# A change to a kernel

A Trainium2 kernel in Tile for eight cores. Each change is traced through the code before it is run; then its result is given, and at the end why.

## The inputs

From the reference program:

~~~python
kernel_name = 'mk_prb_d1_jaxref_r4_ee1492'
~~~

The reference program's inputs, by name, type and shape, before any split over the cores:

~~~text
L0_attn_x: bfloat16 [8, 1024, 256]
L0_attn_W1: bfloat16 [256, 1024]
L0_attn_b1: bfloat16 [1024]
L0_attn_W2: bfloat16 [256, 256]
L0_attn_b2: bfloat16 [256]
L0_attn_gamma: bfloat16 [256]
L0_attn_beta: bfloat16 [256]
L0_ffn_ln1_g: bfloat16 [256]
L0_ffn_ln1_b: bfloat16 [256]
L0_ffn_w1: bfloat16 [1024, 256]
L0_ffn_b1: bfloat16 [1024]
L0_ffn_ln2_g: bfloat16 [1024]
L0_ffn_ln2_b: bfloat16 [1024]
L0_ffn_w2: bfloat16 [256, 1024]
L0_ffn_b2: bfloat16 [256]
~~~

## The kernel

This version passes the check below.

~~~python
import concourse.tile as tile
import concourse.bass as bass
from concourse import mybir
from concourse.masks import make_identity
F32 = mybir.dt.float32
BF = mybir.dt.bfloat16
I32 = mybir.dt.int32
ALU = mybir.AluOpType
ACTF = mybir.ActivationFunctionType
AX = mybir.AxisListType
EPS = 1e-5
GROUP = [list(range(8))]
def input_shard_spec():
    return {"L0_attn_x": (("core_a", "core_b", "hbm"), None, None)}
def kernel(tc, ins, outs):
    with tc.manual_schedule(engines={mybir.EngineType.PE, mybir.EngineType.Activation, mybir.EngineType.DVE,
                                    mybir.EngineType.Pool, mybir.EngineType.SP}):
        _kernel(tc, ins, outs)
def _kernel(tc, ins, outs):
    nc = tc.nc
    P = 128
    x_d = ins["L0_attn_x"]
    out_v = outs[0].rearrange("r (p j) d -> p r (j d)", p=P)
    with (
        tc.tile_pool(name="cst", bufs=1) as cst,
        tc.tile_pool(name="wrk", bufs=4) as wrk,
        tc.tile_pool(name="big", bufs=1) as big,
        tc.tile_pool(name="att", bufs=4) as attp,
        tc.tile_pool(name="evr", bufs=2) as evp,
        tc.tile_pool(name="psu", bufs=2, space=bass.MemoryType.PSUM) as psu,
        tc.tile_pool(name="psa", bufs=1, space=bass.MemoryType.PSUM) as psa,
        tc.tile_pool(name="psm", bufs=1, space=bass.MemoryType.PSUM) as psm,
    ):
        def misc(shape, dt=F32):
            return psm.tile(shape, dt, name="misc")
        x_sb = cst.tile([P, 8, 256], BF, name="x_sb")
        xv = x_d[0].rearrange("(p j) d -> p j d", p=P)
        W1_sb = cst.tile([P, 2, 1024], BF, name="W1_sb")
        W1v = ins["L0_attn_W1"].rearrange("(c p) e -> p c e", p=P)
        vo = {}
        off = 0
        for nm in ("L0_attn_gamma", "L0_attn_beta", "L0_ffn_ln1_g",
                   "L0_ffn_ln1_b", "L0_ffn_ln2_g", "L0_ffn_ln2_b", "L0_ffn_b1"):
            vo[nm] = off
            off += ins[nm].shape[0] // P
        vecs = cst.tile([off, P], BF, name="vecs")
        def vload(eng, nm):
            n = ins[nm].shape[0] // P
            eng.dma_start(out=vecs[vo[nm]:vo[nm] + n, :], in_=ins[nm].rearrange("(a b) -> a b", b=P))
        nc.sync.dma_start(out=x_sb[:, 0:2, :], in_=xv[:, 0:2, :])
        nc.scalar.dma_start(out=x_sb[:, 2:4, :], in_=xv[:, 2:4, :])
        nc.sync.dma_start(out=W1_sb[:, :, 512:1024], in_=W1v[:, :, 512:1024])
        b1r = cst.tile([8, P], BF, name="b1r")
        nc.scalar.dma_start(out=b1r[:], in_=ins["L0_attn_b1"].rearrange("(a b) -> a b", b=P))
        bv_pad = cst.tile([P, 256], BF, name="bv_pad")
        nc.vector.memset(bv_pad[:], 0.0)
        ones_bf = cst.tile([P, 512], BF, name="ones_bf")
        nc.vector.memset(ones_bf[:], 1.0)
        nc.sync.dma_start(out=W1_sb[:, :, 256:512], in_=W1v[:, :, 256:512])
        nc.sync.dma_start(out=bv_pad[0:1, :], in_=ins["L0_attn_b1"].rearrange("(a b) -> a b", a=1)[:, 256:512])
        nc.sync.dma_start(out=x_sb[:, 4:8, :], in_=xv[:, 4:8, :])
        for nm in vo:
            vload(nc.sync, nm)
        nc.sync.dma_start(out=W1_sb[:, :, 0:256], in_=W1v[:, :, 0:256])
        w1_sb = cst.tile([P, 8, 256], BF, name="w1_sb")
        nc.sync.dma_start(out=w1_sb[:], in_=ins["L0_ffn_w1"].rearrange("(c p) d -> p c d", p=P))
        w2_sb = cst.tile([P, 2, 1024], BF, name="w2_sb")
        nc.sync.dma_start(out=w2_sb[:], in_=ins["L0_ffn_w2"].rearrange("(c p) h -> p c h", p=P))
        W2_sb = cst.tile([P, 2, 256], BF, name="W2_sb")
        nc.sync.dma_start(out=W2_sb[:], in_=ins["L0_attn_W2"].rearrange("(c p) d -> p c d", p=P))
        b2_bc = cst.tile([P, 2, 256], BF, name="b2_bc")
        for i, nm in enumerate(("L0_attn_b2", "L0_ffn_b2")):
            nc.sync.dma_start(out=b2_bc[:, i, :], in_=ins[nm].rearrange("(a b) -> a b", a=1).to_broadcast([P, 256]))
        dum = cst.tile([P, 1], F32, name="dum")
        epst = cst.tile([P, 1], F32, name="epst")
        nc.vector.memset(epst[:], EPS)
        nc.scalar.activation(dum[:], epst[:], ACTF.Sqrt, scale=1.0)
        mhalf = cst.tile([P, 8], F32, name="mhalf")
        nc.gpsimd.memset(mhalf[:], -0.5)
        ident = cst.tile([P, P], BF, name="ident")
        make_identity(nc, ident[:])
        pidx = cst.tile([P, 1], I32, name="pidx")
        nc.gpsimd.iota(pidx[:], pattern=[[0, 1]], base=0, channel_multiplier=1)
        vpad = cst.tile([P, 8, 2304], BF, name="vpad")
        masks = cst.tile([P, 2], F32, name="masks")
        pbit = cst.tile([P, 1], I32, name="pbit")
        warm = misc([P, 512])
        def warm_up(n):
            for _ in range(n):
                nc.tensor.matmul(warm[:], lhsT=ones_bf[:, 0:P], rhs=ones_bf[:], start=True, stop=True)
        warm_up(8)
        W2c = cst.tile([P, 2, 257], BF, name="W2c")
        W2f = cst.tile([P, 8, 257], BF, name="W2f")
        c256 = cst.tile([P, P], BF, name="c256")
        c1024 = cst.tile([P, P], BF, name="c1024")
        cmean = cst.tile([P, P], F32, name="cmean")
        def vzero(lo, hi):
            nc.gpsimd.memset(vpad[:, lo:hi, :].rearrange("p a b -> p (a b)").bitcast(F32), 0.0)
        def late_consts():
            vzero(0, 4)
            nc.vector.tensor_scalar(pbit[:], pidx[:], 27, 31, op0=ALU.logical_shift_left, op1=ALU.logical_shift_right)
            nc.vector.tensor_copy(masks[:, 1:2], pbit[:])
            nc.vector.tensor_scalar(masks[:, 0:1], masks[:, 1:2], -1.0, 1.0, op0=ALU.mult, op1=ALU.add)
        def later_consts():
            vzero(4, 8)
            nc.gpsimd.memset(c256[:], 1.0 / 256)
            nc.gpsimd.memset(c1024[:], 1.0 / 1024)
            nc.gpsimd.memset(cmean[:], 1.0 / 262144)
            nc.gpsimd.memset(W2c[:, :, 256:257], 1.0)
            nc.gpsimd.memset(W2f[:, :, 256:257], 1.0)
        mv = cst.tile([P, 8, 2], F32, name="mv")
        r1 = cst.tile([P, 8], F32, name="r1")
        r12 = cst.tile([P, 8], F32, name="r12")
        xn = cst.tile([P, 8, 256], BF, name="xn")
        xnT = cst.tile([P, 4, 2, 256], BF, name="xnT")
        b1T = cst.tile([P, 8], F32, name="b1T")
        vT = cst.tile([P, off], F32, name="vT")
        def vcol(nm, i):
            return vT[:, vo[nm] + i: vo[nm] + i + 1]
        def ln_stat(j):
            st = wrk.tile([P, 6], F32, name="bst")
            nc.vector.bn_stats(st[:], x_sb[:, j, :])
            nc.vector.bn_aggr(mv[:, j, :], st[:])
        def ln_r(j0, nj):
            ve = wrk.tile([P, 4], F32, name="ve")
            nc.gpsimd.tensor_scalar(ve[:, 0:nj], mv[:, j0:j0 + nj, 1], EPS, None, op0=ALU.add)
            nc.gpsimd.tensor_tensor(r1[:, j0:j0 + nj], ve[:, 0:nj], mhalf[:, 0:nj], op=ALU.pow)
        def ln_x(j):
            nc.vector.tensor_scalar(xn[:, j, :], x_sb[:, j, :], mv[:, j, 0:1], r1[:, j:j + 1],
                                    op0=ALU.subtract, op1=ALU.mult)
        def ln_r_act(j0, nj):
            sd = wrk.tile([P, 2], F32, name="sd")
            nc.scalar.activation(sd[:], mv[:, j0:j0 + nj, 1], ACTF.Sqrt, bias=epst[:], scale=1.0)
            return sd
        def bn(j):
            st = wrk.tile([P, 6], F32, name="bst")
            nc.vector.bn_stats(st[:], x_sb[:, j, :])
            return st
        def agg(j, st):
            nc.vector.bn_aggr(mv[:, j, :], st[:])
        st0 = bn(0)
        st1 = bn(1)
        agg(0, st0)
        agg(1, st1)
        sd01 = ln_r_act(0, 2)
        st2 = bn(2)
        st3 = bn(3)
        agg(2, st2)
        agg(3, st3)
        sd23 = ln_r_act(2, 2)
        nc.vector.reciprocal(r1[:, 0:2], sd01[:])
        ln_x(0)
        ln_x(1)
        nc.vector.reciprocal(r1[:, 2:4], sd23[:])
        ln_x(2)
        ln_x(3)
        tp0 = psu.tile([P, 3, 1024], BF, name="u")
        tp1 = psa.tile([P, 1024], BF, name="av")
        def tp_pair(jj, tp):
            for j in (2 * jj, 2 * jj + 1):
                for c in range(2):
                    o = (2 * c + j % 2) * P
                    nc.tensor.transpose(tp[:, o:o + P], xn[:, j, c * P:(c + 1) * P], ident[:])
        tp_pair(0, tp0[:, 0, :])
        nc.scalar.activation(xnT[:, 0, :, :].rearrange("p c t -> p (c t)"), tp0[:, 0, 0:512], ACTF.Copy)
        nc.scalar.activation(dum[:], epst[:], ACTF.Silu, scale=1.0)
        warm_up(2)
        tp_pair(1, tp1)
        nc.vector.tensor_copy(xnT[:, 1, :, :].rearrange("p c t -> p (c t)"), tp1[:, 0:512])
        warm_up(2)
        tpb = misc([P, 8], BF)
        nc.tensor.transpose(tpb[:], b1r[:], ident[0:8, 0:8])
        nc.vector.tensor_copy(b1T[:], tpb[:])
        late_consts()
        later_consts()
        qT = cst.tile([P, 2, 1024], BF, name="qT")
        kT = cst.tile([P, 2, 1024], BF, name="kT")
        km = cst.tile([P, 2, 2, 1024], BF, name="km")
        uT = cst.tile([P, 2, 1024], BF, name="uT")
        PROJ = {"q": (qT, 512), "k": (kT, 768), "u": (uT, 0)}
        def proj_unit(*items):
            st = {}
            def S():
                pt = st["pt"] = psu.tile([P, 3, 512], F32, name="u")
                bank = 0
                for it in items:
                    if it[0] == "v":
                        for i in range(4):
                            j = it[1] + i
                            o = pt[:, bank + i // 2, (i % 2) * 256:(i % 2) * 256 + 256]
                            for kc in range(2):
                                nc.tensor.matmul(o, lhsT=xnT[:, j // 2, kc, (j % 2) * P:(j % 2 + 1) * P], rhs=W1_sb[:, kc, 256:512],
                                                 start=kc == 0, stop=False)
                            nc.tensor.matmul(o, lhsT=ones_bf[:, 0:P], rhs=bv_pad[:], start=False, stop=True)
                        bank += 2
                    else:
                        nm, c, hf = it
                        base = PROJ[nm][1]
                        for kc in range(2):
                            nc.tensor.matmul(pt[:, bank, :], lhsT=W1_sb[:, kc, base + c * P: base + (c + 1) * P],
                                             rhs=xnT[:, 2 * hf:2 * hf + 2, kc, :], start=kc == 0, stop=kc == 1)
                        bank += 1
            def A():
                pt = st["pt"]
                bank = 0
                i = 0
                while i < len(items):
                    it = items[i]
                    if it[0] == "v":
                        j0 = it[1]
                        src = pt[:, bank:bank + 2, :].rearrange("p a (b h e) -> p (a b) h e", b=2, e=16)
                        dst = vpad[:, j0:j0 + 4, :].rearrange("p j (h f) -> p j h f", f=144)[:, :, :, 0:16]
                        nc.scalar.activation(dst, src, ACTF.Silu, scale=1.0)
                        bank += 2
                        i += 1
                    else:
                        nm, c, hf = it
                        k = i
                        while k + 1 < len(items) and items[k + 1] == (nm, c, hf + k + 1 - i):
                            k += 1
                        n = k - i + 1
                        dst, base = PROJ[nm]
                        t0, t1 = hf * 512, (hf + n) * 512
                        nc.scalar.activation(dst[:, c, t0:t1], pt[:, bank:bank + n, :].rearrange("p a b -> p (a b)"),
                                             ACTF.Silu, bias=b1T[:, base // P + c:base // P + c + 1], scale=1.0)
                        if nm == "k":
                            for par in range(2):
                                nc.vector.tensor_scalar(km[:, c, par, t0:t1], kT[:, c, t0:t1],
                                                        masks[:, par:par + 1], None, op0=ALU.mult)
                        bank += n
                        i = k + 1
            return (S, A, None, True)
        s12 = cst.tile([P, 4], F32, name="s12")
        wq1 = cst.tile([P, 2, 1024], BF, name="wq1")
        wq2 = cst.tile([P, 8, 256], BF, name="wq2")
        xc = cst.tile([P, 8, 256], F32, name="xc")
        hT = cst.tile([P, 2, 1024], BF, name="hT")
        gT = cst.tile([P, 8, 1024], BF, name="gT")
        F_sb = cst.tile([P, 8, 258], F32, name="F_sb")
        wt1 = cst.tile([P, 8, 256], BF, name="wt1")
        wt2 = cst.tile([P, 2, 1024], BF, name="wt2")
        wg2 = w1_sb
        wga = cst.tile([P, 2, 256], BF, name="wga")
        cv = cst.tile([P, 256], F32, name="cv")
        ghs = cst.tile([P, 4], F32, name="ghs")
        rs = [cst.tile([P, 4], F32, name="rs%d" % i) for i in range(2)]
        thr = cst.tile([P, 4], F32, name="thr")
        def rowsum(w, i, hh):
            nc.vector.tensor_reduce(rs[i][:, hh:hh + 1], w[:, hh * 512:(hh + 1) * 512], axis=AX.X, op=ALU.add,
                                    apply_absolute_value=True)
        def mean_scale(i):
            pm = misc([P, 4])
            nc.tensor.matmul(pm[:], lhsT=cmean[:], rhs=rs[i][:], start=True, stop=True)
            nc.vector.tensor_reduce(s12[:, i:i + 1], pm[:], axis=AX.X, op=ALU.add)
            nc.vector.tensor_scalar(s12[:, i:i + 1], s12[:, i:i + 1], EPS, None, op0=ALU.max)
            nc.vector.tensor_scalar(thr[:, 2 * i:2 * i + 1], s12[:, i:i + 1], 0.5, None, op0=ALU.mult)
            nc.vector.tensor_scalar(thr[:, 2 * i + 1:2 * i + 2], s12[:, i:i + 1], -0.5, None, op0=ALU.mult)
        def ternary(dst, w, i, hh):
            sl = slice(hh * 512, (hh + 1) * 512)
            neg = wrk.tile([P, 512], BF, name="neg")
            nc.vector.tensor_scalar(neg[:], w[:, sl], thr[:, 2 * i + 1:2 * i + 2], None, op0=ALU.is_lt)
            nc.vector.scalar_tensor_tensor(dst[:, sl], w[:, sl], thr[:, 2 * i:2 * i + 1], neg[:],
                                           op0=ALU.is_gt, op1=ALU.subtract)
        def xn2_tile(j):
            t = wrk.tile([P, 256], BF, name="xn2")
            nc.vector.tensor_scalar(t[:], x_sb[:, j, :], mv[:, j, 0:1], r12[:, j:j + 1],
                                    op0=ALU.subtract, op1=ALU.mult)
            return t
        queue = []
        w1f = w1_sb[:].rearrange("p c d -> p (c d)")
        w2f = w2_sb[:].rearrange("p c h -> p (c h)")
        wt1f = wt1[:].rearrange("p c d -> p (c d)")
        wt2f = wt2[:].rearrange("p c h -> p (c h)")
        xn2 = {}
        bb = big.tile([P, 10, P], BF, name="bb")
        def add(pe, dve, fn, *args):
            queue.append((pe, dve, fn, args))
        def gap():
            add(0, 9999, lambda: None)
        def step_bg(busy):
            pe = dve = cnt = 0
            while queue:
                p, d, fn, args = queue[0]
                if p and (busy or cnt):
                    break
                if cnt and dve + d > 1150:
                    break
                queue.pop(0)
                fn(*args)
                pe += p
                dve += d
                cnt += 1
            return pe
        def xnT_half1():
            tp = misc([P, 2, 512], BF)
            for j in range(4, 8):
                for c in range(2):
                    o = (2 * c + j % 2) * P
                    nc.tensor.transpose(tp[:, j // 2 - 2, o:o + P], xn[:, j, c * P:(c + 1) * P], ident[:])
            for qq in range(2):
                nc.vector.tensor_copy(xnT[:, 2 + qq, :, :].rearrange("p c t -> p (c t)"), tp[:, qq, :])
        def vecs_T():
            tpv = misc([P, off], BF)
            nc.tensor.transpose(tpv[:], vecs[:], ident[0:off, 0:off])
            nc.vector.tensor_copy(vT[:], tpv[:])
            for c in range(2):
                nc.gpsimd.tensor_scalar(bb[:, c, :], ones_bf[:, 0:P], vcol("L0_attn_beta", c), None, op0=ALU.mult)
            for hc in range(8):
                nc.gpsimd.tensor_scalar(bb[:, 2 + hc, :], ones_bf[:, 0:P], vcol("L0_ffn_ln2_b", hc), None, op0=ALU.mult)
        def second_norm():
            vv = wrk.tile([P, 8], F32, name="vv")
            nc.gpsimd.tensor_mul(vv[:], r1[:], r1[:])
            nc.gpsimd.tensor_mul(vv[:], vv[:], mv[:, :, 1])
            nc.gpsimd.tensor_scalar(vv[:], vv[:], EPS, None, op0=ALU.add)
            nc.gpsimd.tensor_tensor(vv[:], vv[:], mhalf[:], op=ALU.pow)
            nc.gpsimd.tensor_mul(r12[:], r1[:], vv[:])
        def scale1():
            mean_scale(0)
            for k in range(2):
                nm = ("L0_ffn_ln1_g", "L0_ffn_ln1_b")[k]
                nc.vector.tensor_scalar(ghs[:, 2 * k:2 * k + 2], vT[:, vo[nm]:vo[nm] + 2], s12[:, 0:1], None, op0=ALU.mult)
        def hT_norm(j):
            xn2[j] = xn2_tile(j)
        def hT_make(gidx):
            tp = misc([P, 2, 512], BF)
            for jj in range(4):
                for c in range(2):
                    nc.tensor.transpose(tp[:, c, jj * P:(jj + 1) * P], xn2[4 * gidx + jj][:, c * P:(c + 1) * P], ident[:])
            for c in range(2):
                nc.vector.tensor_scalar(hT[:, c, gidx * 512:(gidx + 1) * 512], tp[:, c, :],
                                        ghs[:, c:c + 1], ghs[:, 2 + c:3 + c], op0=ALU.mult, op1=ALU.add)
        def wq1_make(c):
            tp = misc([P, 1024], BF)
            for hc in range(8):
                nc.tensor.transpose(tp[:, hc * P:(hc + 1) * P], wt1[:, hc, c * P:(c + 1) * P], ident[:])
            nc.vector.tensor_copy(wq1[:, c, :], tp[:])
        def wq2_make(hq):
            tp = misc([P, 4, 256], BF)
            for i in range(4):
                for c in range(2):
                    nc.tensor.transpose(tp[:, i, c * P:(c + 1) * P], wt2[:, c, (4 * hq + i) * P:(4 * hq + i + 1) * P], ident[:])
            nc.vector.tensor_copy(wq2[:, 4 * hq:4 * hq + 4, :], tp[:])
        def wg2_make(h0):
            for hc in range(h0, h0 + 4):
                nc.vector.tensor_scalar(wg2[:, hc, :], wq2[:, hc, :], vcol("L0_ffn_ln2_g", hc), None, op0=ALU.mult)
        def wga_make():
            for c in range(2):
                nc.vector.tensor_scalar(wga[:, c, :], W2_sb[:, c, :], vcol("L0_attn_gamma", c), None, op0=ALU.mult)
            nc.vector.tensor_add(cv[:], b2_bc[:, 0, :], b2_bc[:, 1, :])
        def W2c_make():
            cm = misc([P, 256])
            for c in range(2):
                nc.tensor.matmul(cm[:], lhsT=c256[:], rhs=wga[:, c, :], start=c == 0, stop=c == 1)
            cms = big.tile([P, 256], F32, name="cms")
            nc.vector.tensor_copy(cms[:], cm[:])
            for c in range(2):
                nc.gpsimd.tensor_sub(W2c[:, c, 0:256], wga[:, c, :], cms[:])
        def W2f_make():
            cm = misc([P, 256])
            for hc in range(8):
                nc.tensor.matmul(cm[:], lhsT=c1024[:], rhs=wg2[:, hc, :], start=hc == 0, stop=hc == 7)
            cms = big.tile([P, 256], F32, name="cms2")
            nc.vector.tensor_copy(cms[:], cm[:])
            for hc in range(8):
                nc.gpsimd.tensor_sub(W2f[:, hc, 0:256], wg2[:, hc, :], cms[:])
        def cv_a():
            pa = xn2["pa"] = misc([P, 2, 256])
            for c in range(2):
                nc.tensor.matmul(pa[:, 0, :], lhsT=bb[:, c, :], rhs=W2_sb[:, c, :], start=c == 0, stop=c == 1)
            for hc in range(8):
                nc.tensor.matmul(pa[:, 1, :], lhsT=bb[:, 2 + hc, :], rhs=wq2[:, hc, :], start=hc == 0, stop=hc == 7)
            nc.vector.tensor_add(cv[:], cv[:], pa[:, 0, :])
            nc.vector.scalar_tensor_tensor(cv[:], pa[:, 1, :], s12[:, 1:2], cv[:], op0=ALU.mult, op1=ALU.add)
            for j in range(8):
                nc.gpsimd.tensor_add(xc[:, j, :], x_sb[:, j, :], cv[:])
        def stat2(j):
            ln_stat(j)
            ln_stat(j + 1)
            if j == 6:
                ln_r(4, 4)
        add(0, 1000, stat2, 4)
        add(0, 1000, stat2, 6)
        add(0, 602, rowsum, w1f, 0, 0)
        add(0, 602, rowsum, w1f, 0, 1)
        for j in range(4, 8):
            add(0, 256, ln_x, j)
        add(0, 1, second_norm)
        add(1024, 662, xnT_half1)
        add(0, 602, rowsum, w1f, 0, 2)
        add(0, 602, rowsum, w1f, 0, 3)
        add(40, 106, vecs_T)
        add(512, 800, scale1)
        for hh in range(4):
            add(0, 800, ternary, wt1f, w1f, 0, hh)
            if hh >= 1:
                add(0, 256, hT_norm, hh - 1)
        add(0, 256, hT_norm, 3)
        add(1024, 662, hT_make, 0)
        add(0, 256, hT_norm, 4)
        add(0, 256, hT_norm, 5)
        add(1024, 600, wq1_make, 0)
        add(0, 256, hT_norm, 6)
        add(0, 256, hT_norm, 7)
        add(1024, 600, wq1_make, 1)
        add(1024, 662, hT_make, 1)
        for hh in range(4):
            add(0, 602, rowsum, w2f, 1, hh)
        add(512, 600, mean_scale, 1)
        for hh in range(4):
            add(0, 800, ternary, wt2f, w2f, 1, hh)
        add(0, 700, wga_make)
        add(1024, 600, wq2_make, 0)
        add(1024, 600, wq2_make, 1)
        add(512, 333, W2c_make)
        add(0, 520, wg2_make, 0)
        add(0, 520, wg2_make, 4)
        add(2048, 333, W2f_make)
        add(2560, 800, cv_a)
        def rsqrt_from(dst, S, Q, n, eps, cnt, lo=0, hi=128, last=False):
            m2 = wrk.tile([P, cnt], F32, name="m2%d" % cnt)
            if last:
                nc.scalar.activation(m2[lo:hi], S, ACTF.Square, scale=1.0 / n)
            else:
                nc.vector.scalar_tensor_tensor(m2[lo:hi], S, 1.0 / (n * n), S, op0=ALU.mult, op1=ALU.mult)
            var = wrk.tile([P, cnt], F32, name="var%d" % cnt)
            nc.vector.scalar_tensor_tensor(var[lo:hi], Q, 1.0 / n, m2[lo:hi], op0=ALU.mult, op1=ALU.subtract)
            eng = nc.vector if last else nc.gpsimd
            eng.tensor_scalar(var[lo:hi], var[lo:hi], 0.0, eps, op0=ALU.max, op1=ALU.add)
            if last:
                sd = wrk.tile([P, 1], F32, name="sdt")
                nc.scalar.activation(sd[lo:hi], var[lo:hi], ACTF.Sqrt, scale=1.0)
                nc.vector.reciprocal(dst, sd[lo:hi])
            else:
                nc.gpsimd.tensor_tensor(dst, var[lo:hi], mhalf[lo:hi, 0:cnt], op=ALU.pow)
        rF = cst.tile([P, 8], F32, name="rF")
        def bg_ffn():
            pf = {}
            def part(j, hh):
                if hh == 0:
                    pf[j] = misc([P, 258])
                    gj = gT[:, :, j * P:(j + 1) * P]
                    pf[j, 1] = attp.tile([P, 8, P], BF, name="gsq", bufs=2)
                    nc.vector.tensor_mul(pf[j, 1][:], gj, gj)
                for hc in range(4 * hh, 4 * hh + 4):
                    nc.tensor.matmul(pf[j][:, 0:257], lhsT=gT[:, hc, j * P:(j + 1) * P], rhs=W2f[:, hc, :],
                                     start=hc == 0, stop=hc == 7)
            def sums(j):
                for hc in range(8):
                    nc.tensor.matmul(pf[j][:, 257:258], lhsT=pf[j, 1][:, hc, :], rhs=ones_bf[:, 0:1],
                                     start=hc == 0, stop=hc == 7)
                nc.vector.tensor_copy(F_sb[:, j, :], pf[j][:])
            def factor(j0):
                sl = slice(j0, j0 + 4)
                rr = wrk.tile([P, 4], F32, name="rr")
                rsqrt_from(rr[:], F_sb[:, sl, 256], F_sb[:, sl, 257], 1024, EPS, 4)
                nc.gpsimd.tensor_mul(rF[:, sl], rr[:], s12[:, 1:2].to_broadcast([P, 4]))
            def fold(j):
                nc.vector.scalar_tensor_tensor(xc[:, j, :], F_sb[:, j, 0:256], rF[:, j:j + 1], xc[:, j, :],
                                               op0=ALU.mult, op1=ALU.add)
            for j in range(8):
                add(1028, 600, part, j, 0)
                add(1028, 0, part, j, 1)
                add(1024, 333, sums, j)
                if j % 4 == 3:
                    add(0, 300, factor, j - 3)
                if j == 5:
                    for jj in range(4):
                        add(0, 396, fold, jj)
            gap()
            for jj in range(4, 8):
                add(0, 396, fold, jj)
        zT = cst.tile([P, 2, 1024], BF, name="zT")
        zsq = cst.tile([P, 2, 1024], BF, name="zsq")
        Y_sb = F_sb
        rY = cst.tile([P, 8], F32, name="rY")
        yo = xn
        def y_matmul(py, q0, m, part=None):
            lo = q0 % P
            hi = lo + m
            for c in range(2):
                if part is None or part == c:
                    nc.tensor.matmul(py[lo:hi, 0:257], lhsT=zT[:, c, q0:q0 + m], rhs=W2c[:, c, :], start=c == 0, stop=c == 1)
        def q_matmul(py, q0, m):
            lo = q0 % P
            hi = lo + m
            for c in range(2):
                nc.tensor.matmul(py[lo:hi, 257:258], lhsT=zsq[:, c, q0:q0 + m], rhs=ones_bf[:, 0:1],
                                 start=c == 0, stop=c == 1)
        def bg_out(q0, n):
            m = min(n, P)
            lo = q0 % P
            hi = lo + m
            j0, nj = q0 // P, (n + P - 1) // P
            def ymul(j):
                py = misc([P, 258])
                y_matmul(py, j * P + lo, m)
                q_matmul(py, j * P + lo, m)
                nc.vector.tensor_copy(Y_sb[lo:hi, j, :], py[lo:hi, :])
            def factor():
                sl = slice(j0, j0 + nj)
                rsqrt_from(rY[lo:hi, sl], Y_sb[lo:hi, sl, 256], Y_sb[lo:hi, sl, 257], 256, EPS * 2.0 ** 20, nj, lo=lo, hi=hi)
            def fin(j):
                nc.vector.scalar_tensor_tensor(yo[lo:hi, j, :], Y_sb[lo:hi, j, 0:256], rY[lo:hi, j:j + 1], xc[lo:hi, j, :],
                                               op0=ALU.mult, op1=ALU.add)
            for j in range(j0, j0 + nj):
                add(800, 333, ymul, j)
            add(0, 300, factor)
            gap()
            for j in range(j0, j0 + nj):
                add(0, 396, fin, j)
                if nj == 1 or (j - j0) % 2 == 1:
                    add(0, 0, gather, j - min(1, nj - 1), min(2, nj), lo, hi)
        tail = {}
        def tail_pre(q0, m):
            py = tail["py"] = misc([P, 258])
            y_matmul(py, q0, m, 0)
        def tail_out(q0, m):
            j, lo, hi = q0 // P, q0 % P, q0 % P + m
            py = tail["py"]
            y_matmul(py, q0, m, 1)
            q_matmul(py, q0, m)
            rsqrt_from(rY[lo:hi, j:j + 1], py[lo:hi, 256:257], py[lo:hi, 257:258], 256, EPS * 2.0 ** 20, 1, lo=lo, hi=hi, last=True)
            nc.vector.scalar_tensor_tensor(yo[lo:hi, j, :], py[lo:hi, 0:256], rY[lo:hi, j:j + 1], xc[lo:hi, j, :],
                                           op0=ALU.mult, op1=ALU.add)
            gather(j, 1, lo, hi)
        def gather(j0, nj, lo, hi):
            ev = evp.tile([P, 8, nj * 256], BF, name="ev%d_%d" % (nj, lo), bufs=nj)
            src = yo[lo:hi, j0:j0 + nj, :].rearrange("p j d -> p (j d)")
            with tc.collective(replica_groups=GROUP, shared_outs=[ev[lo:hi]], sems=1) as cc:
                (recv,) = cc.sems
                cc.remote_dma_broadcast_einops(ev[lo:hi], src, remote_sem=recv, repeat="R p f -> S p R f")
                cc.wait_inc(recv, 16, acquire=[ev[lo:hi]])
            nc.sync.dma_start(out=out_v[lo:hi, :, j0 * 256:(j0 + nj) * 256], in_=ev[lo:hi])
        def att_unit(blocks):
            st = {}
            def S():
                ut = st["ut"] = psu.tile([P, 3, 512], F32, name="u")
                for ki in range(max(512 // b["n"] for b in blocks)):
                    for i, b in enumerate(blocks):
                        n = b["n"]
                        if ki >= 512 // n:
                            continue
                        c, g, par = b["c"], b["g"], b["par"]
                        kt = b["kt0"] + ki
                        nc.tensor.matmul(ut[:, i, ki * n:(ki + 1) * n],
                                         lhsT=km[32 * g:32 * g + 32, c, par, kt * P:(kt + 1) * P],
                                         rhs=qT[32 * g:32 * g + 32, c, b["q0"]:b["q0"] + n],
                                         start=True, stop=True)
            def A():
                nb = len(blocks)
                at = st["at"] = attp.tile([P, 3, 512], BF, name="at")
                nc.scalar.activation(at[:, 0:nb, :].rearrange("p a b -> p (a b)"),
                                     st["ut"][:, 0:nb, :].rearrange("p a b -> p (a b)"), ACTF.Silu, scale=1.0)
            def V(part, tiled):
                at = st["at"]
                s0 = blocks[0]["sec"]
                mine = [(i, b) for i, b in enumerate(blocks) if (b["sec"] is s0) == (part == 0)]
                if not mine:
                    return
                sec = mine[0][1]["sec"]
                if sec["av"] is None:
                    sec["av"] = psa.tile([P, 512], F32, name="av")
                    tiled = False
                n = sec["n"]
                nk = 512 // n
                order = [(ki, i, b) for ki in range(nk) for i, b in mine]
                for ki, i, b in order:
                    hh = 2 * b["g"] + b["par"]
                    base = b["c"] * 1152 + hh * P
                    lo, hi = (32 * b["g"], 32 * b["g"] + 32) if tiled and sec["left"] > 1 else (0, P)
                    nc.tensor.matmul(sec["av"][lo:hi, 0:n], lhsT=vpad[:, b["kt0"] + ki, base + lo:base + hi],
                                     rhs=at[:, i, ki * n:(ki + 1) * n],
                                     start=sec["left"] == 64, stop=sec["left"] == 1)
                    sec["left"] -= 1
                if sec["left"] == 0:
                    sec["done"](sec)
            return (S, A, V)
        pend = []
        units = []
        def flush():
            if pend:
                units.append(att_unit(list(pend)))
                pend.clear()
        def section(q0, n, c, specials=None, last=False):
            nk = 512 // n
            def done(sec):
                nc.vector.tensor_mul(zT[:, c, q0:q0 + n], sec["av"][:, 0:n], uT[:, c, q0:q0 + n])
                nc.vector.tensor_mul(zsq[:, c, q0:q0 + n], zT[:, c, q0:q0 + n], zT[:, c, q0:q0 + n])
                if c == 1:
                    if last:
                        tail_out(q0, n)
                    else:
                        bg_out(q0, n)
            sec = {"av": None, "left": 64, "done": done, "n": n}
            cnt = 0
            for ktg in range(8 // nk):
                for par in range(2):
                    for g in range(4):
                        if specials and cnt in specials:
                            for sp in specials[cnt]:
                                units.append(sp)
                        pend.append(dict(c=c, g=g, par=par, kt0=ktg * nk, q0=q0, n=n, sec=sec))
                        cnt += 1
                        if len(pend) == 3:
                            flush()
        def gelu_units():
            blks = [(hc, hf) for hf in range(2) for hc in range(8)]
            us = []
            for i0 in range(0, 16, 3):
                bs = blks[i0:i0 + 3]
                def mk(bs):
                    st = {}
                    def S():
                        pt = st["pt"] = psu.tile([P, 3, 512], F32, name="u")
                        for i, (hc, hf) in enumerate(bs):
                            for kc in range(2):
                                nc.tensor.matmul(pt[:, i, :], lhsT=wq1[:, kc, hc * P:(hc + 1) * P],
                                                 rhs=hT[:, kc, hf * 512:(hf + 1) * 512], start=kc == 0, stop=kc == 1)
                    def A():
                        for i, (hc, hf) in enumerate(bs):
                            g = gT[:, hc, hf * 512:(hf + 1) * 512]
                            nc.scalar.activation(g, st["pt"][:, i, :], ACTF.Gelu, bias=vcol("L0_ffn_b1", hc), scale=1.0)
                    return (S, A, None, True)
                us.append(mk(bs))
            def start_ffn(part, tiled):
                if part == 0:
                    bg_ffn()
            us[-1] = (us[-1][0], us[-1][1], start_ffn, True)
            return us
        kq = proj_unit(("k", 0, 0), ("q", 0, 0))
        section(0, 512, 0, {
            27: [proj_unit(("k", 0, 1), ("v", 4))],
            42: [proj_unit(("k", 1, 0), ("k", 1, 1))],
            48: [proj_unit(("q", 1, 0), ("u", 0, 0), ("u", 0, 1))],
            54: [proj_unit(("u", 1, 0), ("u", 1, 1))],
        })
        section(0, 512, 1, {15: gelu_units()})
        section(512, 256, 0, {0: [proj_unit(("q", 0, 1), ("q", 1, 1))]})
        section(512, 256, 1)
        section(768, 128, 0)
        section(768, 128, 1)
        section(896, 64, 0)
        section(896, 64, 1)
        section(960, 64, 0)
        section(960, 64, 1, last=True)
        flush()
        def v_bank(pool_tile, j0):
            for i in range(2):
                o = pool_tile[:, i * 256:(i + 1) * 256]
                for kc in range(2):
                    nc.tensor.matmul(o, lhsT=xnT[:, j0 // 2, kc, i * P:(i + 1) * P], rhs=W1_sb[:, kc, 256:512],
                                     start=kc == 0, stop=False)
                nc.tensor.matmul(o, lhsT=ones_bf[:, 0:P], rhs=bv_pad[:], start=False, stop=True)
        def v_evac(pool_tile, j0):
            src = pool_tile[:].rearrange("p (b h e) -> p b h e", b=2, e=16)
            dst = vpad[:, j0:j0 + 2, :].rearrange("p j (h f) -> p j h f", f=144)[:, :, :, 0:16]
            nc.scalar.activation(dst, src, ACTF.Silu, scale=1.0)
        kq[0]()
        kq[1]()
        vm = misc([P, 512])
        v_bank(vm, 0)
        v_evac(vm, 0)
        units[0][0]()
        va = psa.tile([P, 512], F32, name="av")
        v_bank(va, 2)
        n = len(units)
        for i in range(n):
            units[i][1]()
            if i == 0:
                v_evac(va, 2)
            if i + 1 < n:
                units[i + 1][0]()
            busy = i + 1 < n and len(units[i + 1]) > 3
            cost = step_bg(busy)
            tiled = busy or cost >= 300
            if i >= 2 and units[i - 2][2]:
                units[i - 2][2](1, tiled)
            if i >= 1 and units[i - 1][2]:
                units[i - 1][2](0, tiled)
        while queue:
            step_bg(False)
        tail_pre(960, 64)
        units[-2][2](1, False)
        units[-1][2](0, False)
        units[-1][2](1, False)
~~~

## The check

Each version is built for the chip and then run in the instruction-level simulator with its race detector on. The run must end, and the outputs must be finite and agree with the reference within bounds. A version can fail by a data race, a semaphore race, a deadlock, NaN or inf, wrong values, a read of memory that it has not written, or a refusal by the build. The simulator fills memory that was never written with NaN and refuses most reads of bytes that still belong to an earlier tile. Tile gives a tile its slot at its first write; tiles of one tag take their slots in the order in which the code first writes them, while other ready work may be reordered; a deadlock over slots is found when the kernel is built.

## Change 1, to the kernel above

~~~diff
--- before.py
+++ after.py
@@ -75,12 +75,12 @@
         epst = cst.tile([P, 1], F32, name="epst")
         nc.vector.memset(epst[:], EPS)
         nc.scalar.activation(dum[:], epst[:], ACTF.Sqrt, scale=1.0)
+        pidx = cst.tile([P, 1], I32, name="pidx")
+        nc.gpsimd.iota(pidx[:], pattern=[[0, 1]], base=0, channel_multiplier=1)
         mhalf = cst.tile([P, 8], F32, name="mhalf")
         nc.gpsimd.memset(mhalf[:], -0.5)
         ident = cst.tile([P, P], BF, name="ident")
         make_identity(nc, ident[:])
-        pidx = cst.tile([P, 1], I32, name="pidx")
-        nc.gpsimd.iota(pidx[:], pattern=[[0, 1]], base=0, channel_multiplier=1)
         vpad = cst.tile([P, 8, 2304], BF, name="vpad")
         masks = cst.tile([P, 2], F32, name="masks")
         pbit = cst.tile([P, 1], I32, name="pbit")
@@ -88,7 +88,7 @@
         def warm_up(n):
             for _ in range(n):
                 nc.tensor.matmul(warm[:], lhsT=ones_bf[:, 0:P], rhs=ones_bf[:], start=True, stop=True)
-        warm_up(8)
+        warm_up(7)
         W2c = cst.tile([P, 2, 257], BF, name="W2c")
         W2f = cst.tile([P, 8, 257], BF, name="W2f")
         c256 = cst.tile([P, P], BF, name="c256")
@@ -97,10 +97,12 @@
         def vzero(lo, hi):
             nc.gpsimd.memset(vpad[:, lo:hi, :].rearrange("p a b -> p (a b)").bitcast(F32), 0.0)
         def late_consts():
-            vzero(0, 4)
             nc.vector.tensor_scalar(pbit[:], pidx[:], 27, 31, op0=ALU.logical_shift_left, op1=ALU.logical_shift_right)
             nc.vector.tensor_copy(masks[:, 1:2], pbit[:])
             nc.vector.tensor_scalar(masks[:, 0:1], masks[:, 1:2], -1.0, 1.0, op0=ALU.mult, op1=ALU.add)
+        late_consts()
+        vzero(0, 2)
+        vzero(2, 4)
         def later_consts():
             vzero(4, 8)
             nc.gpsimd.memset(c256[:], 1.0 / 256)
@@ -143,92 +145,83 @@
         agg(0, st0)
         agg(1, st1)
         sd01 = ln_r_act(0, 2)
+        nc.scalar.activation(dum[:], epst[:], ACTF.Silu, scale=1.0)
         st2 = bn(2)
-        st3 = bn(3)
-        agg(2, st2)
-        agg(3, st3)
-        sd23 = ln_r_act(2, 2)
         nc.vector.reciprocal(r1[:, 0:2], sd01[:])
+        tpb = misc([P, 8], BF)
+        nc.tensor.transpose(tpb[:], b1r[:], ident[0:8, 0:8])
         ln_x(0)
         ln_x(1)
-        nc.vector.reciprocal(r1[:, 2:4], sd23[:])
-        ln_x(2)
-        ln_x(3)
-        tp0 = psu.tile([P, 3, 1024], BF, name="u")
-        tp1 = psa.tile([P, 1024], BF, name="av")
+        nc.vector.tensor_copy(b1T[:], tpb[:])
         def tp_pair(jj, tp):
             for j in (2 * jj, 2 * jj + 1):
                 for c in range(2):
                     o = (2 * c + j % 2) * P
                     nc.tensor.transpose(tp[:, o:o + P], xn[:, j, c * P:(c + 1) * P], ident[:])
-        tp_pair(0, tp0[:, 0, :])
-        nc.scalar.activation(xnT[:, 0, :, :].rearrange("p c t -> p (c t)"), tp0[:, 0, 0:512], ACTF.Copy)
-        nc.scalar.activation(dum[:], epst[:], ACTF.Silu, scale=1.0)
-        warm_up(2)
-        tp_pair(1, tp1)
-        nc.vector.tensor_copy(xnT[:, 1, :, :].rearrange("p c t -> p (c t)"), tp1[:, 0:512])
-        warm_up(2)
-        tpb = misc([P, 8], BF)
-        nc.tensor.transpose(tpb[:], b1r[:], ident[0:8, 0:8])
-        nc.vector.tensor_copy(b1T[:], tpb[:])
-        late_consts()
+        def tp_evac(jj, tp):
+            nc.vector.tensor_copy(xnT[:, jj, :, :].rearrange("p c t -> p (c t)"), tp)
+        tp0 = psa.tile([P, 1024], BF, name="av")
+        tp_pair(0, tp0)
+        tp_evac(0, tp0[:, 0:512])
+        st3 = bn(3)
+        agg(2, st2)
+        agg(3, st3)
+        ln_r(2, 2)
         later_consts()
         qT = cst.tile([P, 2, 1024], BF, name="qT")
         kT = cst.tile([P, 2, 1024], BF, name="kT")
         km = cst.tile([P, 2, 2, 1024], BF, name="km")
         uT = cst.tile([P, 2, 1024], BF, name="uT")
         PROJ = {"q": (qT, 512), "k": (kT, 768), "u": (uT, 0)}
+        def proj_mm(o, nm, c, t0, n):
+            base = PROJ[nm][1]
+            for kc in range(2):
+                rhs = xnT[:, t0 // 256, kc, :] if n == 256 else xnT[:, t0 // 256:t0 // 256 + 2, kc, :]
+                nc.tensor.matmul(o[:, 0:n], lhsT=W1_sb[:, kc, base + c * P: base + (c + 1) * P], rhs=rhs,
+                                 start=kc == 0, stop=kc == 1)
+        def proj_evac(src, nm, c, t0, n):
+            dst, base = PROJ[nm]
+            nc.scalar.activation(dst[:, c, t0:t0 + n], src, ACTF.Silu, bias=b1T[:, base // P + c:base // P + c + 1], scale=1.0)
+            if nm == "k":
+                for par in range(2):
+                    nc.vector.tensor_scalar(km[:, c, par, t0:t0 + n], kT[:, c, t0:t0 + n],
+                                            masks[:, par:par + 1], None, op0=ALU.mult)
+        def v_bank(pt, j0):
+            for i in range(2):
+                o = pt[:, i * 256:(i + 1) * 256]
+                for kc in range(2):
+                    nc.tensor.matmul(o, lhsT=xnT[:, j0 // 2, kc, i * P:(i + 1) * P], rhs=W1_sb[:, kc, 256:512],
+                                     start=kc == 0, stop=False)
+                nc.tensor.matmul(o, lhsT=ones_bf[:, 0:P], rhs=bv_pad[:], start=False, stop=True)
+        def v_evac(pt, j0):
+            src = pt.rearrange("p (b h e) -> p b h e", b=2, e=16)
+            dst = vpad[:, j0:j0 + 2, :].rearrange("p j (h f) -> p j h f", f=144)[:, :, :, 0:16]
+            nc.scalar.activation(dst, src, ACTF.Silu, scale=1.0)
         def proj_unit(*items):
             st = {}
             def S():
                 pt = st["pt"] = psu.tile([P, 3, 512], F32, name="u")
-                bank = 0
-                for it in items:
+                for bank, it in enumerate(items):
                     if it[0] == "v":
-                        for i in range(4):
-                            j = it[1] + i
-                            o = pt[:, bank + i // 2, (i % 2) * 256:(i % 2) * 256 + 256]
-                            for kc in range(2):
-                                nc.tensor.matmul(o, lhsT=xnT[:, j // 2, kc, (j % 2) * P:(j % 2 + 1) * P], rhs=W1_sb[:, kc, 256:512],
-                                                 start=kc == 0, stop=False)
-                            nc.tensor.matmul(o, lhsT=ones_bf[:, 0:P], rhs=bv_pad[:], start=False, stop=True)
-                        bank += 2
+                        v_bank(pt[:, bank, :], it[1])
                     else:
-                        nm, c, hf = it
-                        base = PROJ[nm][1]
-                        for kc in range(2):
-                            nc.tensor.matmul(pt[:, bank, :], lhsT=W1_sb[:, kc, base + c * P: base + (c + 1) * P],
-                                             rhs=xnT[:, 2 * hf:2 * hf + 2, kc, :], start=kc == 0, stop=kc == 1)
-                        bank += 1
+                        proj_mm(pt[:, bank, :], *it)
             def A():
                 pt = st["pt"]
-                bank = 0
                 i = 0
                 while i < len(items):
                     it = items[i]
                     if it[0] == "v":
-                        j0 = it[1]
-                        src = pt[:, bank:bank + 2, :].rearrange("p a (b h e) -> p (a b) h e", b=2, e=16)
-                        dst = vpad[:, j0:j0 + 4, :].rearrange("p j (h f) -> p j h f", f=144)[:, :, :, 0:16]
-                        nc.scalar.activation(dst, src, ACTF.Silu, scale=1.0)
-                        bank += 2
+                        v_evac(pt[:, i, :], it[1])
                         i += 1
                     else:
-                        nm, c, hf = it
-                        k = i
-                        while k + 1 < len(items) and items[k + 1] == (nm, c, hf + k + 1 - i):
+                        nm, c, t0, n = it
+                        k = i + 1
+                        while k < len(items) and items[k][0:3] == (nm, c, t0 + n):
+                            n += items[k][3]
                             k += 1
-                        n = k - i + 1
-                        dst, base = PROJ[nm]
-                        t0, t1 = hf * 512, (hf + n) * 512
-                        nc.scalar.activation(dst[:, c, t0:t1], pt[:, bank:bank + n, :].rearrange("p a b -> p (a b)"),
-                                             ACTF.Silu, bias=b1T[:, base // P + c:base // P + c + 1], scale=1.0)
-                        if nm == "k":
-                            for par in range(2):
-                                nc.vector.tensor_scalar(km[:, c, par, t0:t1], kT[:, c, t0:t1],
-                                                        masks[:, par:par + 1], None, op0=ALU.mult)
-                        bank += n
-                        i = k + 1
+                        proj_evac(pt[:, i:k, :].rearrange("p a b -> p (a b)")[:, 0:n], nm, c, t0, n)
+                        i = k
             return (S, A, None, True)
         s12 = cst.tile([P, 4], F32, name="s12")
         wq1 = cst.tile([P, 2, 1024], BF, name="wq1")
@@ -361,8 +354,10 @@
                 nc.tensor.matmul(cm[:], lhsT=c1024[:], rhs=wg2[:, hc, :], start=hc == 0, stop=hc == 7)
             cms = big.tile([P, 256], F32, name="cms2")
             nc.vector.tensor_copy(cms[:], cm[:])
-            for hc in range(8):
-                nc.gpsimd.tensor_sub(W2f[:, hc, 0:256], wg2[:, hc, :], cms[:])
+            xn2["cms"] = cms
+        def W2f_sub(h0):
+            nc.vector.tensor_sub(W2f[:, h0:h0 + 4, 0:256], wg2[:, h0:h0 + 4, :],
+                                 xn2["cms"][:].rearrange("p (a d) -> p a d", a=1).to_broadcast([P, 4, 256]))
         def cv_a():
             pa = xn2["pa"] = misc([P, 2, 256])
             for c in range(2):
@@ -378,6 +373,10 @@
             ln_stat(j + 1)
             if j == 6:
                 ln_r(4, 4)
+        def xnT_q1():
+            tp = misc([P, 1024], BF)
+            tp_pair(1, tp)
+            tp_evac(1, tp[:, 0:512])
         add(0, 1000, stat2, 4)
         add(0, 1000, stat2, 6)
         add(0, 602, rowsum, w1f, 0, 0)
@@ -415,6 +414,8 @@
         add(0, 520, wg2_make, 0)
         add(0, 520, wg2_make, 4)
         add(2048, 333, W2f_make)
+        add(0, 1100, W2f_sub, 0)
+        add(0, 1100, W2f_sub, 4)
         add(2560, 800, cv_a)
         def rsqrt_from(dst, S, Q, n, eps, cnt, lo=0, hi=128, last=False):
             m2 = wrk.tile([P, cnt], F32, name="m2%d" % cnt)
@@ -445,6 +446,7 @@
                     nc.tensor.matmul(pf[j][:, 0:257], lhsT=gT[:, hc, j * P:(j + 1) * P], rhs=W2f[:, hc, :],
                                      start=hc == 0, stop=hc == 7)
             def sums(j):
+                part(j, 1)
                 for hc in range(8):
                     nc.tensor.matmul(pf[j][:, 257:258], lhsT=pf[j, 1][:, hc, :], rhs=ones_bf[:, 0:1],
                                      start=hc == 0, stop=hc == 7)
@@ -459,14 +461,13 @@
                                                op0=ALU.mult, op1=ALU.add)
             for j in range(8):
                 add(1028, 600, part, j, 0)
-                add(1028, 0, part, j, 1)
-                add(1024, 333, sums, j)
+                add(1036, 333, sums, j)
+                gap()
                 if j % 4 == 3:
                     add(0, 300, factor, j - 3)
                 if j == 5:
                     for jj in range(4):
                         add(0, 396, fold, jj)
-            gap()
             for jj in range(4, 8):
                 add(0, 396, fold, jj)
         zT = cst.tile([P, 2, 1024], BF, name="zT")
@@ -627,16 +628,21 @@
                     bg_ffn()
             us[-1] = (us[-1][0], us[-1][1], start_ffn, True)
             return us
-        kq = proj_unit(("k", 0, 0), ("q", 0, 0))
-        section(0, 512, 0, {
-            27: [proj_unit(("k", 0, 1), ("v", 4))],
-            42: [proj_unit(("k", 1, 0), ("k", 1, 1))],
-            48: [proj_unit(("q", 1, 0), ("u", 0, 0), ("u", 0, 1))],
-            54: [proj_unit(("u", 1, 0), ("u", 1, 1))],
+        section(0, 256, 0, {
+            6: [proj_unit(("k", 0, 256, 256), ("v", 2))],
+            15: [proj_unit(("k", 0, 512, 512), ("v", 4))],
+            21: [proj_unit(("v", 6), ("u", 0, 0, 512))],
+            27: [proj_unit(("q", 0, 256, 512), ("q", 0, 768, 256))],
         })
-        section(0, 512, 1, {15: gelu_units()})
-        section(512, 256, 0, {0: [proj_unit(("q", 0, 1), ("q", 1, 1))]})
-        section(512, 256, 1)
+        section(256, 512, 0, {
+            10: [proj_unit(("k", 1, 0, 512), ("k", 1, 512, 512))],
+            22: [proj_unit(("q", 1, 0, 512), ("q", 1, 512, 512))],
+            34: [proj_unit(("u", 0, 512, 512), ("u", 1, 0, 512))],
+            46: [proj_unit(("u", 1, 512, 512))],
+            58: gelu_units(),
+        })
+        section(0, 256, 1)
+        section(256, 512, 1)
         section(768, 128, 0)
         section(768, 128, 1)
         section(896, 64, 0)
@@ -644,42 +650,34 @@
         section(960, 64, 0)
         section(960, 64, 1, last=True)
         flush()
-        def v_bank(pool_tile, j0):
-            for i in range(2):
-                o = pool_tile[:, i * 256:(i + 1) * 256]
-                for kc in range(2):
-                    nc.tensor.matmul(o, lhsT=xnT[:, j0 // 2, kc, i * P:(i + 1) * P], rhs=W1_sb[:, kc, 256:512],
-                                     start=kc == 0, stop=False)
-                nc.tensor.matmul(o, lhsT=ones_bf[:, 0:P], rhs=bv_pad[:], start=False, stop=True)
-        def v_evac(pool_tile, j0):
-            src = pool_tile[:].rearrange("p (b h e) -> p b h e", b=2, e=16)
-            dst = vpad[:, j0:j0 + 2, :].rearrange("p j (h f) -> p j h f", f=144)[:, :, :, 0:16]
-            nc.scalar.activation(dst, src, ACTF.Silu, scale=1.0)
-        kq[0]()
-        kq[1]()
+        tpk = psu.tile([P, 3, 512], F32, name="u")
+        proj_mm(tpk[:, 0, :], "k", 0, 0, 256)
+        proj_evac(tpk[:, 0, 0:256], "k", 0, 0, 256)
+        proj_mm(tpk[:, 1, :], "q", 0, 0, 256)
+        proj_evac(tpk[:, 1, 0:256], "q", 0, 0, 256)
+        for j in range(2, 4):
+            ln_x(j)
         vm = misc([P, 512])
         v_bank(vm, 0)
-        v_evac(vm, 0)
+        v_evac(vm[:], 0)
         units[0][0]()
-        va = psa.tile([P, 512], F32, name="av")
-        v_bank(va, 2)
+        xnT_q1()
         n = len(units)
         for i in range(n):
             units[i][1]()
-            if i == 0:
-                v_evac(va, 2)
             if i + 1 < n:
                 units[i + 1][0]()
             busy = i + 1 < n and len(units[i + 1]) > 3
             cost = step_bg(busy)
-            tiled = busy or cost >= 300
+            tiled = busy or cost >= 300 or i >= n - 3
             if i >= 2 and units[i - 2][2]:
                 units[i - 2][2](1, tiled)
             if i >= 1 and units[i - 1][2]:
                 units[i - 1][2](0, tiled)
+        nc.scalar.activation(dum[:], epst[:], ACTF.Sqrt, scale=1.0)
         while queue:
             step_bg(False)
         tail_pre(960, 64)
-        units[-2][2](1, False)
-        units[-1][2](0, False)
-        units[-1][2](1, False)
+        units[-2][2](1, True)
+        units[-1][2](0, True)
+        units[-1][2](1, True)
~~~

### Trace

1. The diff, in order.
 - `pidx`/`iota` moves ahead of `mhalf`; `warm_up(8)` becomes 7, on the single `misc` bank.
 - `late_consts()` runs at once, without `vzero(0, 4)`; `vzero(0, 2)` and `vzero(2, 4)` follow it.
 - LN prologue: only tiles j=0 and 1 are normalised first; `tp0` moves to the `av` tag; `r1[:, 2:4]` now comes from `ln_r` on Pool; `tpb` moves earlier.
 - `proj_mm`, `proj_evac`, `v_bank` and `v_evac` are factored out; `proj_unit` items become (nm, c, t0, n) or ("v", j0), one bank each.
 - `W2f_sub` on Vector replaces eight Pool subtractions; `xnT_q1` is added.
 - `part(j, 1)` moves inside `sums`, and the gaps move.
 - Sections become (0,256), (256,512) for c=0, then the same for c=1, with new special positions.
 - The start sequence uses `tpk`, then `xnT_q1()`; the last V calls are tiled, and a Sqrt is added before the drain.

2. Constants. `pbit` reads `pidx`, which `iota` wrote earlier in the code; both masks are written before `proj_evac` for "k" reads them. `vzero` covers j 0-3 before `v_evac(vm[:], 0)`, and `later_consts` still zeroes 4-7 before any v item. `b1T` is copied from `tpb` before `tpk` is evacuated. This closes.

3. PSUM. `u` takes 2 x 3 banks, `av` 1 and `misc` 1, for 8 banks. On `misc`: `warm` is last used by `warm_up(7)`, then come `tpb`, `vm` and the tile of `xnT_q1`, each evacuated before the next is written. On `av`: `tp0` is drained by `tp_evac(0, ...)` before a section's tile is first written. No cycle over slots shows.

4. First projections. `proj_mm(tpk[:, 0, :], "k", 0, 0, 256)` reads `xnT[:, 0, kc, :]`, which `tp_evac(0, ...)` wrote. `W1_sb` columns 768-895 were loaded by DMA. `v_bank(vm, 0)` also reads `xnT[:, 0]`. `ln_x(2)` and `ln_x(3)` precede `xnT_q1()`, which writes `xnT[:, 1]` before the loop. So quarters 0 and 1 are ready; quarters 2 and 3 have one writer, `xnT_half1`, which sits in `queue`.

5. Positions of the units in section (0,256,0): nk = 2, 32 blocks, three to a unit. Blocks 0-2 form index 0 and 3-5 index 1. The special at 6 is index 2. Blocks 6-8, 9-11 and 12-14 are indices 3, 4, 5. The special at 15, `proj_unit(("k", 0, 512, 512), ("v", 4))`, is index 6. The special at 21 is index 9 and that at 27 is index 12.

6. Index 2 is emitted by `units[i + 1][0]()` at i=1. It reads `xnT[:, 1]` for k 256-511 and `v_bank(..., 2)`. Written; closed. Block 8 is the first with kt0=2 and is in index 3, whose S follows the A of index 2; closed.

7. Question: is `xnT[:, 2:4]` written before the S of index 6? That S is emitted at i=5, ahead of the `step_bg` of i=5, so only the calls at i=0 to 4 count. The queue starts stat2 (1000), stat2 (1000), rowsum (602), rowsum (602), four ln_x (256 each), second_norm (1), xnT_half1 (pe 1024, dve 662).
 - i=0: stat2 4; the next would give 2000 > 1150, break.
 - i=1: busy, as unit 2 has four entries; stat2 6 has p=0 and runs; then 1602, break.
 - i=2: rowsum 0; the next gives 1204, break.
 - i=3: rowsum 1 602, ln_x 4 858, ln_x 5 1114; the next gives 1370, break.
 - i=4: ln_x 6, ln_x 7, second_norm, 513 in all; xnT_half1 has p=1024 and cnt=3, so `if p and (busy or cnt)` breaks.
 `xnT_half1` is still queued after i=4.

8. At i=5, `units[5][1]()` runs, then `units[6][0]()`. `proj_mm` with t0=512 and n=512 takes `xnT[:, 2:4, kc, :]` as rhs, and `v_bank(pt[:, 1, :], 4)` takes `xnT[:, 2, kc, ...]` as lhsT. No instruction earlier in the code has written those bytes. `step_bg(True)` at i=5 then breaks at once on `xnT_half1`. It runs only at i=6, after index 6 has also been evacuated by its A.

9. Could reordering save it? Tile takes dependencies in code order, so the later `xnT_half1` copy is a write after read against these matmuls and is held behind them. `xnT` is a `cst` tile written once, so no older trip left valid data in quarters 2 and 3. The matmul reads memory never written, on every schedule. Under the simulator's fill the operands are NaN, which would go through Silu into `kT`, `km` and `vpad`.

10. The old order differs here: its special at 27 was index 9, with S at i=8, and the same queue put `xnT_half1` ahead of that. The earlier position 15 is what removes the margin.

11. Gelu at 58 of section (256,512,0): 90 blocks make 30 units, plus 8 specials, so index 38, with S at i=37. Continuing the count: xnT_half1 at i=6, vecs_T at 9, scale1 at 10, ternary at 11-14, hT_make 0 at 16, wq1_make at 18 and 19, hT_make 1 at 20. All precede 37; closed.

12. Other places. `W2f_sub` is queued after `W2f_make` and before `bg_ffn`'s parts; its Vector operands are SBUF with a broadcast of `cms2`. `sums` runs hc 4-7 before the copy of `pf[j]`. `bg_out(256, 512)` gives j0=2, nj=4, lo=0 and gathers pairs 2-3 and 4-5. The tiled tail keeps the last matmul at full height through `sec["left"] > 1`.

13. Weighing. The one fault found is certain and early: unit 6 reads `xnT[:, 2:4]` before its only writer. The forecast is a read of never-written memory, which may instead be reported as the NaN it brings; no build refusal or ordering fault shows ahead of it.

Verdict before the run: it reads memory that it has not written, or goes out of bounds (chance of passing: 4 in 100).

### Result

The version read memory that it had not written, or went out of bounds.

~~~text
concourse.bass_interp.WorkerFailure: Worker process crashed during simulation: 1 (exit code 1), 2 (exit code 1), 3 (exit code 1), 4 (exit code 1), 5 (exit code 1), 6 (exit code 1), 7 (exit code 1), 8 (exit code 1)
Worker 1 raised RuntimeError: Attempt to read data for sbuf tensor xnT_190 (id: 33) accessed memory that's uninitialized
(The other workers' errors are in this exception's `raised`, and on stderr.)
~~~

## Trying a fix

Steps 7 and 8 of the trace already found this fault. The tensor `xnT_190` in worker 1's message is `xnT`; all eight workers crashed. `proj_mm` and `v_bank` of unit 6 read quarters 2 and 3 before `xnT_half1` writes them. That writer must leave `queue` by i=4; block 16 prevents a later special.

~~~diff
--- before.py
+++ after.py
@@ -380,10 +380,10 @@
         add(0, 1000, stat2, 4)
         add(0, 1000, stat2, 6)
-        add(0, 602, rowsum, w1f, 0, 0)
-        add(0, 602, rowsum, w1f, 0, 1)
         for j in range(4, 8):
             add(0, 256, ln_x, j)
         add(0, 1, second_norm)
         add(1024, 662, xnT_half1)
+        add(0, 602, rowsum, w1f, 0, 0)
+        add(0, 602, rowsum, w1f, 0, 1)
         add(0, 602, rowsum, w1f, 0, 2)
         add(0, 602, rowsum, w1f, 0, 3)
~~~

The stat2 calls run at i=0 and 1, the four ln_x and second_norm at i=2 (1025), and xnT_half1 at i=3, before the S of unit 6 at i=5. The four w1 rowsums follow at i=4 to 7, so vecs_T and scale1 stay at 9 and 10, and the gelu inputs remain ready before 37. No PSUM is added. What remains is a fault the first one hid, in the broadcast of W2f_sub, the new sections or the tiled tail; none shows by recount. Chance of passing: 88 in 100.

The patched version passed the check.

The run confirms that `xnT_half1` now comes before its readers and that no second fault stops the check; the patched version was not run on a chip. It does not test the replayed trips one by one. The patch cures the fault by order of emission: the matmuls of unit 6 now come after the copies of `xnT_half1`, and Tile makes them wait for those copies. It keeps every line of the change and gives up only the earlier place of `rowsum, w1f, 0, 0` and `rowsum, w1f, 0, 1`.

## Why change 1 failed

Rule, from the code: `step_bg` emits queued work while the kernel is traced, so the reader's place in `units` decides whether its producer already exists. Tile takes dependencies in that order and cannot put a producer emitted later in front of its reader.

In the first kernel the first reader of quarters 2 and 3 was emitted at i=8 and `xnT_half1` at i=5. The S of a trip comes before its `step_bg`, so `xnT_half1` could have slipped by two trips, to i=7, and still come first; nothing in the code enforced that slack.

A chip would be harmed, as the code shows: keys and values would come from leftover SBUF bytes.

The trace in hindsight. Steps 7 and 8 decided the case, and they hold.

The result settles the doubt left in step 13, whether NaN or a refused read would be reported: the read was refused, so the NaN that step 9 follows into `kT`, `km` and `vpad` did not get that far. The failing run does not show all the clearances of steps 2 to 6 and 12, though the kernel was built, so no deadlock over the slots of step 3 was found; the patched version keeps those lines, and there they met no fault. None of the steps rested on left-out lines.

To carry over. When a change moves a consumer earlier in a list that is interleaved with a cost-budgeted background queue, or lets its producer leave the queue later, replay the queue trip by trip and check that the producer is emitted before the consumer, counting the order inside a trip too.
